# A change to a kernel

A Trainium2 kernel in raw Bass for eight cores. Each change is traced through the code before it is run; then its result is given, and at the end why.

## The inputs

From the reference program:

~~~python
kernel_name = 'mk_macaron_d2_jaxref_r8_d034b1'
~~~

The reference program's inputs, by name, type and shape, before any split over the cores:

~~~text
L0_attn_x: float32 [8, 256, 128]
L0_attn_Wqkv: float32 [384, 128]
L0_attn_Wproj: float32 [128, 128]
L0_attn_bproj: float32 [128]
L0_ffn_norm_g: float32 [128]
L0_ffn_norm_b: float32 [128]
L0_ffn_slot_g: float32 [128]
L0_ffn_slot_b: float32 [128]
L0_ffn_scale: float32 [1]
L0_ffn_slot_embeds: float32 [16, 64, 128]
L0_ffn_Wg: float32 [16, 128, 256]
L0_ffn_bg: float32 [16, 256]
L0_ffn_Wu: float32 [16, 128, 256]
L0_ffn_bu: float32 [16, 256]
L0_ffn_Wd: float32 [16, 256, 128]
L0_ffn_bd: float32 [16, 128]
L1_attn_Wq: float32 [128, 128]
L1_attn_Wk: float32 [128, 128]
L1_attn_Wv: float32 [128, 128]
L1_attn_Wo: float32 [128, 128]
L1_attn_bo: float32 [128]
L1_attn_proj: float32 [16, 32, 8]
L1_ffn_w1_w: float32 [512, 128]
L1_ffn_w1_s: float32 [512]
L1_ffn_w2_w: float32 [512, 128]
L1_ffn_w2_s: float32 [512]
L1_ffn_h1_w: float32 [512, 512]
L1_ffn_h1_s: float32 [512]
L1_ffn_h2_w: float32 [512, 512]
L1_ffn_h2_s: float32 [512]
L1_ffn_w3_w: float32 [128, 512]
L1_ffn_w3_s: float32 [128]
~~~

## The kernel

This version passes the check below. Parts that the changes do not touch are left out, as marked.

~~~python
from contextlib import ExitStack
import concourse.bass as bass
import concourse.mybir as mybir
import numpy as np
ALU = mybir.AluOpType
ACT = mybir.ActivationFunctionType
F32 = mybir.dt.float32
F32R = mybir.dt.float32r
BF16 = mybir.dt.bfloat16
I32 = mybir.dt.int32
AX_X = mybir.AxisListType.X
AX_XY = mybir.AxisListType.XY
P = 128
CORES, SEQ, D = 8, 256, 128
PER = SEQ // P
EXPERTS, SLOTS, FE = 16, 64, 256
NSLOT = EXPERTS * SLOTS
ST = NSLOT // P
BANKS_L = ST // 2
EW = 3 * FE
W_BIAS, W_DOWN, PAIR = 2 * EW, 2 * EW + 2 * FE, 2 * EW + 2 * FE + D
HEADS, HD = 16, 8
FEAT = 32
HF = HEADS * FEAT
FG = HF // P
HG = HEADS // FG
QK_BANKS = ((0, 6), (1, 3))
NORM_BANK = (3, 2, 3, 3)
PHI_BANK = ((0, 1), (4, 5))
VA = HG * HD + HG
HID = 512
HK = HID // P
W12, H1 = 2 * HID, 2 * HID + HK * HID
H2 = H1 + HK * HID
FFW = H2 + HK * D
LOW = H2 // ST
LN_EPS = 1e-5
ATT_EPS = 1e-6
QK_SCALE = HD ** -0.5
MIXTURE_TILES = 13056
SLOT_BANK = (2, 3)
DISP_BANK = (4, 5, 6, 4)
SUM_BANK = (7, 5, 7, 5)
ROWS_BY = ("PPAA", "VVAA")
TOKENS = PER * D
CHECKS = (2, 3, 5, 6)
LEAD = 4
WARM = {"start": 18, "slots": 2, "m0": 10, "la_features": 2, "la_kv": 2, "la_sums": 3, "la": 0, "m1": 10, "f0": 4, "fa_sums": 3, "fa": 8}
STAGES = ("m0", "la", "m1", "f0", "fa", "f1")
BEFORE = dict(zip(STAGES, ("ld",) + STAGES[:-1]))
LN_TOTALS = dict(moments=2 * PER, var=PER, rstd=PER, z=PER, zturned=PER)
MOE_TOTALS = dict(
    LN_TOTALS, zt0=1, zt1=1, affine=1, z_full=1, logits=BANKS_L, max_s=BANKS_L, exp=ST, rz=1, disp_turned=BANKS_L,
    disp_a=BANKS_L // 2, disp_b=BANKS_L // 2, slots=BANKS_L, slots_t=BANKS_L, max_part=PER, max_turned=1, negmax_n=1, shifted=BANKS_L,
    comb=BANKS_L, gate_up=ST, biased=ST, gelu=ST, hmid=ST, hturned=ST, hmid_t=ST, down=ST, eout=ST, combined=PER, zcol=PER)
FFN_TOTALS = dict(
    LN_TOTALS, zhi=PER, zlo=PER, gate=HK, up=HK, silu=HK, mixed=HK, hidden0=HK, hidden1=HK, whole1=HK, whole2=HK, last=PER,
    **{f"{part}{layer}": HK for part in ("hi", "lo") for layer in range(2)})
TOTALS = {"m1": MOE_TOTALS, "f1": FFN_TOTALS}
EARLY = {}
LATE = {}
def columns(table, parts):
    at = 0
    for name, width in parts:
        table[name] = slice(at, at + width)
        at += width
    return at
N_EARLY = columns(EARLY, (("ident", P), ("norm_g", 1), ("norm_b", 1), ("slot_g", 1), ("slot_b", 1), ("scale", 1)))
N_LATE = columns(LATE, (("wqkv", 3 * D), ("wproj", D), ("headmask", D), ("bproj", D), ("bo", D), ("fw", 4 * D),
                        ("wqk_rows", 2 * D), ("proj_bd", HF), ("featmask", VA), ("ffn_s", 4 * HK), ("w3_s", D), ("headcols", HEADS)))
def as32(ap):
    return ap.bitcast(F32)
def build(nc, ins, out):
    with ExitStack() as ctx:
        def sb(name, shape, dtype=F32, scope=ctx):
            return scope.enter_context(nc.sbuf_tensor(name, shape, dtype))
        sems = {}
        def sem(name):
            stage, _, what = name.partition("_")
            if stage in ("m0", "m1", "f0", "f1") and what != "x":
                name = f"{stage[0]}_{what}"
            if name not in sems:
                sems[name] = ctx.enter_context(nc.semaphore(name))
            return sems[name]
        def earlier(name):
            stage, _, what = name.partition("_")
            return TOTALS[stage][what] if stage in TOTALS and what != "x" else 0
        def reached(name, value):
            return sem(name), value + earlier(name)
        class Steps:
            def __init__(self, name):
                self.sem, self.n = sem(name), earlier(name)
            def step(self):
                self.n += 1
                return self.sem, 1
        first = sb("first", [P, TOKENS + N_EARLY])
        x = first[:, 0:TOKENS].rearrange("p (i d) -> p i d", i=PER)
# ... lines 98 to 111 left out
        qk_feat = sb("qk_feat", [P, 2, HF])
        ffw = sb("ffw", [P, FFW])
        ffw_hi = sb("ffw_hi", [P, H2], F32R)
        differs = sb("differs", [P, LOW])
        inexact_sum = sb("inexact_sum", [P, ST])
# ... lines 117 to 125 left out
        z_gained = sb("z_gained", [P, PER, D], F32, moe)
        gate_up = sb("gate_up", [P, LEAD, 2 * FE], F32, moe)
        disp_t = sb("disp_t", [P, ST, SEQ], F32, moe)
        disp = sb("disp", [P, BANKS_L, PER, 2 * P], F32, moe)
# ... lines 130 to 135 left out
        slots_t = sb("slots_t", [P, NSLOT], F32, moe)
        gate = sb("gate", [P, 2, FE], F32, moe)
        hmid = sb("hmid", [P, 2, FE], F32, moe)
        hmid_t = sb("hmid_t", [P, 2, FE], F32, moe)
# ... lines 140 to 164 left out
        fa_o = sb("fa_o", [P, PER, D], F32, fav)
        fa_ot = sb("fa_ot", [P, SEQ], F32, fav)
        fav.close()
        beyond = ExitStack()
        sb("mixture_tiles", [P, MIXTURE_TILES], F32, beyond)
        experts = ExitStack()
        wx = sb("wx", [P, ST, PAIR], F32, experts)
        experts.close()
        ffn = ExitStack()
        fz_hi = sb("fz_hi", [P, SEQ], F32R, ffn)
        fz_lo = sb("fz_lo", [P, SEQ], F32R, ffn)
        silu_out = sb("silu_out", [P, HK, SEQ], F32, ffn)
        act_whole = sb("act_whole", [P, 3, HK, SEQ], F32, ffn)
        act_hi = sb("act_hi", [P, 2, HK, SEQ], F32R, ffn)
        act_lo = sb("act_lo", [P, 2, HK, SEQ], F32R, ffn)
        ffn.close()
        beyond.close()
        ps = ctx.enter_context(nc.psum_tensor("ps", [P, 8, 512], F32))
        block = ctx.enter_context(nc.Block())
        def half(i):
            return slice(i * P, i * P + P)
        def lt(name):
            return late[:, LATE[name]]
        def early_col(name):
            return early[:, EARLY[name]]
        slot_rows = disp[:].rearrange("p k i n -> p (k i n)")[:, 0:NSLOT].rearrange("p (t d) -> p t d", t=ST)
        SH = ST // 2
        def rows_of(h, engine):
            return [h * SH + j for j in range(SH) if ROWS_BY[h][j] == engine]
        @block.sync
        def _(sp):
            for h in range(2):
                sp.dma_start(slot_rows[:, h * SH:h * SH + SH, :].rearrange("p t d -> p (t d)"), ins["slot_embeds"][h])\
                    .then_inc(sem(f"ld_slots{h}"), 16)
            for t in range(ST):
                sp.dma_start(wx[:, t, :], ins["wx"][t]).then_inc(sem(f"ld_pair{t}"), 16)
            sp.dma_start(late[:], ins["late"]).then_inc(sem("ld_late"), 16)
            sp.dma_start(ffw[:], ins["ffw"]).then_inc(sem("ld_ffw"), 16)
            view = out.rearrange("(t p) d -> p t d", p=P)
            sp.wait_ge(sem("f1_x"), 1)
            sp.dma_start(view[:, 0, :], x[:, 0, :]).then_inc(sem("stored"), 16)
            sp.wait_ge(sem("stored"), 16 * PER)
        @block.gpsimd
        def _(pool):
            def reciprocal_deviation(st):
                for i in range(PER):
                    pool.wait_ge(*reached(f"{st}_var", i + 1))
                    pool.tensor_tensor(rstd[st][:, i:i + 1], var[st][:, i:i + 1], half_power[:, 0:1], ALU.pow).then_inc(sem(f"{st}_rstd"), 1)
            def affine_rows(st):
                gain, bias = (norm_rows[:, k * D:k * D + D].unsqueeze(1).broadcast_to([P, PER, D]) for k in range(2))
                if st == "m0":
                    pool.wait_ge(sem("ld_rows"), 16)
                pool.wait_ge(*reached(f"{st}_z", PER))
                pool.tensor_tensor(z_gained[:], z[st][:], gain, ALU.mult).then_inc(sem(f"{st}_affine"), 1)
                pool.wait_ge(*reached(f"{st}_affine", 1))
                pool.tensor_tensor(z_full[:], z_gained[:], bias, ALU.add).then_inc(sem(f"{st}_z_full"), 1)
            def with_bias(st, k, name):
                pool.wait_ge(sem(f"{BEFORE[st]}_x"), PER)
                if k == 0:
                    pool.wait_ge(sem("ld_late"), 16)
                pool.tensor_tensor(x_bias[:, k], x[:], lt(name).unsqueeze(1).broadcast_to([P, PER, D]), ALU.add)\
                    .then_inc(sem(f"{st}_xbias"), 1)
            pool.memset(half_power[:], -0.5).then_inc(sem("pool_const"), 1)
            pool.wait_ge(sem("pool_const"), 1)
            def slot_deviation(h):
                pool.wait_ge(sem("slot_var"), h + 1)
                cut = slice(h * SH, h * SH + SH)
                pool.tensor_tensor(slot_r[:, 1, cut], slot_r[:, 0, cut], half_power[:, 0:SH], ALU.pow).then_inc(sem("slot_rstd"), 1)
            def slot_norms(h):
                pool.wait_ge(sem("slot_shift"), h + 1)
                for t in rows_of(h, "P"):
                    pool.tensor_scalar(slot_rows[:, t, :], slot_rows[:, t, :], slot_r[:, 1, t:t + 1], slot_stat[:, t, 0:1], ALU.mult, ALU.add)\
                        .then_inc(sem(f"slot_normP{h}"), 1)
            slot_deviation(0)
# ... lines 239 to 243 left out
            pool.wait_ge(sem("ld_late"), 16)
            pool.dma_start(ffw_hi[:], ins["ffw"][:, 0:H2]).then_inc(sem("ffw_hi"), 16)
            reciprocal_deviation("la")
            with_bias("la", 0, "bproj")
            pool.wait_ge(sem("w3_half"), 1)
            w3 = ffw[:, H2:].rearrange("p (k d) -> p k d", k=HK)
            pool.wait_ge(sem("ld_ffw"), 16)
            pool.tensor_tensor(w3, w3, w3_half[:].unsqueeze(1).broadcast_to([P, HK, D]), ALU.mult).then_inc(sem("w3_scaled"), 1)
# ... lines 252 to 258 left out
        def _(pe):
            def turn(dst, src):
                return pe.transpose(dst, src, ident)
            def keep_clock(bank, n):
                for _ in range(n):
                    pe.matmul(ps[:, bank, :], zeros[:, 0:P], zeros[:], start=True, stop=True, skip_group_check=True)
            def turn_tokens(st, banks):
                for i in range(PER):
                    pe.wait_ge(*reached(f"{st}_z", i + 1))
                    turn(ps[:, banks[i], 0:P], z[st][:, i, :])\
                        .then_inc(sem(f"{st}_zturned"), 1)
            def turn_slot_rows(h):
                for j in range(SH):
                    who = ROWS_BY[h][j]
                    pe.wait_ge(sem(f"slot_norm{who}{h}"), ROWS_BY[h][:j + 1].count(who))
                    mm = turn(ps[:, SLOT_BANK[h], half(j)], slot_rows[:, h * SH + j, :])
                mm.then_inc(sem("slot_turned"), 1)
            def moe_tensor(st):
# ... lines 277 to 299 left out
                def dispatch_ready(k):
                    pe.wait_ge(*reached(f"{st}_disp_b" if k < 2 else f"{st}_disp_a", k % 2 + 1))
                def turn_dispatch(k):
                    pe.wait_ge(*reached(f"{st}_exp", 2 * k + 2))
                    if k == 3:
                        dispatch_ready(0)
                    for i in range(PER):
                        for h in range(2):
                            mm = turn(ps[:, DISP_BANK[k], i * SEQ + h * P:i * SEQ + h * P + P], disp_t[:, 2 * k + h, half(i)])
                    mm.then_inc(sem(f"{st}_disp_turned"), 1)
                def slots(k):
                    dispatch_ready(k)
                    if k == 0:
                        pe.wait_ge(*reached(f"{st}_z_full", 1))
                    if k >= 2:
                        pe.wait_ge(*reached(f"{st}_slots_t", k - 1))
                    for i in range(PER):
                        mm = pe.matmul(ps[:, SUM_BANK[k], 0:2 * P], z_full[:, i, :], disp[:, k, i, :], start=i == 0, stop=i == PER - 1)
                    mm.then_inc(sem(f"{st}_slots"), 1)
# ... lines 319 to 340 left out
                def gate_and_up(t):
                    pe.wait_ge(*reached(f"{st}_slots_t", BANKS_L if t == 1 else t // 2 + 1))
                    if t >= 2:
                        pe.wait_ge(*reached(f"{st}_biased", t - 1))
                    if st == "m0":
                        pe.wait_ge(sem(f"ld_pair{t}"), 16)
                    for e in range(2):
                        mm = pe.matmul(ps[e * SLOTS:e * SLOTS + SLOTS, 4 + t % 2, :], slots_t[:, t * P + e * SLOTS:t * P + e * SLOTS + SLOTS],
                                       wx[:, t, e * EW:e * EW + 2 * FE], start=True, stop=True)
                    mm.then_inc(sem(f"{st}_gate_up"), 1)
                def turn_hidden(t):
                    pe.wait_ge(*reached(f"{st}_hmid", t + 1))
                    if t < 2:
                        pe.wait_ge(*reached(f"{st}_comb", t + 1))
                    else:
                        pe.wait_ge(*reached(f"{st}_hmid_t", t - 1))
                    for f in range(2):
                        mm = turn(ps[:, t % 2, half(f)], hmid[:, t % 2, half(f)])
                    mm.then_inc(sem(f"{st}_hturned"), 1)
# ... lines 360 to 372 left out
                def combine(t):
                    pe.wait_ge(*reached(f"{st}_eout", t + 1))
                    if t == 0:
                        pe.wait_ge(*reached(f"{st}_comb", BANKS_L))
                        pe.wait_ge(*reached(f"{st}_slots_t", BANKS_L))
                        if st == "m0":
                            pe.wait_ge(sem("twos"), 1)
                    for i in range(PER):
                        mm = pe.matmul(ps[:, 6 + i, 0:D + 1], comb[:, t, half(i)], eout[:, t, 0:D + 1], start=t == 0, stop=t == ST - 1)
                        if t == ST - 1:
                            mm.then_inc(sem(f"{st}_combined"), 1)
# ... lines 384 to 400 left out
            def linear_attention_tensor(st):
                turn_tokens(st, (0, 7))
                pe.wait_ge(sem("ld_late"), 16)
                wqkv = lt("wqkv")
                for k, bank in ((1, 2), (0, 1), (2, 3)):
                    if k == 0:
                        pe.matmul(ps[:, bank, 0:SEQ], wqkv[:, 0:D], la_zt[:], start=True, stop=True).then_inc(sem(f"{st}_queries"), 1)
                        continue
                    for i in range(PER):
                        pe.wait_ge(sem(f"{st}_zt"), i + 1)
                        mm = pe.matmul(ps[:, bank, half(i)], la_zt[:, half(i)], wqkv[:, k * D:k * D + D], start=True, stop=True)
                    mm.then_inc(sem(f"{st}_keys" if k == 1 else f"{st}_values"), 1)
                keep_clock(5, WARM["la_features"])
                pe.wait_ge(sem(f"{st}_kfeat"), 1)
# ... lines 415 to 419 left out
                keep_clock(5, WARM["la_kv"])
                pe.wait_ge(sem(f"{st}_qfeat"), 1)
                pe.wait_ge(sem(f"{st}_kv"), 2)
                for i in range(PER):
                    pe.matmul(ps[:, 4 + i, 0:D + HEADS], la_feat[:, 1, half(i)], la_kv[:], start=True, stop=True).then_inc(sem(f"{st}_sums"), 1)
                keep_clock(6, WARM["la_sums"])
                for i in range(PER):
                    pe.wait_ge(sem(f"{st}_o"), i + 1)
                    turn(ps[:, 2 + i, 0:P], la_o[:, i, :]).then_inc(sem(f"{st}_oturned"), 1)
                for i in range(PER):
                    pe.wait_ge(sem(f"{st}_ot"), i + 1)
                    pe.matmul(ps[:, 7 * i, 0:D], la_ot[:, half(i)], lt("wproj"), start=True, stop=True).then_inc(sem(f"{st}_projected"), 1)
                for k, bank in QK_BANKS:
                    pe.matmul(ps[:, bank, :], lt("wqk_rows")[:, k * D:k * D + D], lt("proj_bd"), start=True, stop=True).then_inc(sem("qk_feat_ps"), 1)
                keep_clock(1, WARM[st])
            def ffn_tensor(st):
                def network(exact):
                    w = ffw_hi if exact else ffw
                    view = (lambda ap: ap) if exact else as32
                    turn_tokens(st, (6, 7))
                    pe.wait_ge(*reached(f"{st}_zhi", PER))
                    for o in range(HK):
                        for bank, block in ((o, o), (4 + o, HK + o)):
                            pe.matmul(ps[:, bank, 0:SEQ], w[:, half(block)], view(fz_hi[:]), start=True, stop=False, skip_group_check=True)
                        pe.wait_ge(*reached(f"{st}_zlo", PER))
                        for bank, block, name in ((o, o, "gate"), (4 + o, HK + o, "up")):
                            pe.matmul(ps[:, bank, 0:SEQ], w[:, half(block)], view(fz_lo[:]), start=False, stop=True, skip_group_check=True)\
                                .then_inc(sem(f"{st}_{name}"), 1)
                    for layer in range(2):
                        def product(k, part, o):
                            at = (W12, H1)[layer] + k * HID + o * P
                            return pe.matmul(ps[:, 4 * layer + o, 0:SEQ], w[:, at:at + P], view(part[:, layer, k, :]),
                                             start=k == 0 and part is act_hi, stop=k == HK - 1 and part is act_lo, skip_group_check=True)
                        first = ((0, "hi"), (0, "lo"), (1, "hi")) if layer == 0 else ((0, "hi"), (1, "hi"), (0, "lo"))
                        for k, name in first + ((1, "lo"), (2, "hi"), (2, "lo")):
                            pe.wait_ge(*reached(f"{st}_{name}{layer}", k + 1))
                            for o in range(HK):
                                if (k, name) == (0, "hi"):
                                    pe.wait_ge(*reached(f"{st}_silu" if layer == 0 else f"{st}_mixed", o + 1))
                                product(k, act_hi if name == "hi" else act_lo, o)
                        pe.wait_ge(*reached(f"{st}_hi{layer}", HK))
                        pe.wait_ge(*reached(f"{st}_lo{layer}", HK))
                        for o in range(HK):
                            product(HK - 1, act_hi, o)
                            product(HK - 1, act_lo, o).then_inc(sem(f"{st}_hidden{layer}"), 1)
                if st == "f0":
                    pe.wait_ge(sem("inexact"), 1)
                    pe.wait_ge(sem("ffw_hi"), 16)
                any_low = pe.value_load(inexact[:], min_val=0, max_val=1)
                with pe.If(any_low != 0):
                    network(False)
                with pe.If(any_low == 0):
                    network(True)
                if st == "f0":
                    pe.wait_ge(sem("w3_scaled"), 1)
                for k in range(HK):
                    pe.wait_ge(*reached(f"{st}_whole2", k + 1))
                    for i in range(PER):
                        mm = pe.matmul(ps[:, i, 0:D], act_whole[:, 2, k, half(i)], ffw[:, H2 + k * D:H2 + k * D + D], start=k == 0, stop=k == HK - 1)
                        if k == HK - 1:
                            mm.then_inc(sem(f"{st}_last"), 1)
                if st != "f1":
                    keep_clock(2, WARM[st])
            def favor_tensor(st):
                fw = lt("fw")
                def transposed(k, tokens, bank):
                    pe.matmul(ps[:, bank, tokens], fw[:, k * D:k * D + D], fa_zt[:, tokens], start=True, stop=True).then_inc(sem(f"{st}_qk"), 1)
                def features(a):
                    pe.matmul(ps[:, 4 + a, :], fa_zt[:, half(a % 2)], qk_feat[:, a // 2, :], start=True, stop=True).then_inc(sem(f"{st}_xw"), 1)
                def norms(k, tiles):
                    for i in tiles:
                        for r in range(2):
                            at = i * P + r * 64
                            mm = pe.matmul(ps[r * 64:r * 64 + 64, NORM_BANK[2 * k + i], i * HEADS:i * HEADS + HEADS], fa_sq[:, k, at:at + 64],
                                           lt("headcols"), start=True, stop=True)
                    mm.then_inc(sem(f"{st}_norms"), 1)
                turn_tokens(st, (6, 7))
                pe.wait_ge(sem(f"{st}_zt"), 1)
                transposed(0, half(0), 0)
                features(0)
# ... lines 500 to 506 left out
                for i in range(PER):
                    mm = pe.matmul(ps[:, 1, half(i)], fa_zt[:, half(i)], fw[:, 2 * D:3 * D], start=True, stop=True)
                mm.then_inc(sem(f"{st}_vrows"), 1)
                norms(0, (1,))
# ... lines 511 to 519 left out
                for i in range(PER):
                    pe.matmul(ps[:, 2, 0:FG * VA], fa_eps[:], va[:, i, :], start=i == 0, stop=False, skip_group_check=True)
                for i in range(PER):
                    pe.wait_ge(sem(f"{st}_exp"), i + 1)
                    for g in range(FG):
                        for r in range(2):
                            at = g * P + r * 64
                            mm = pe.matmul(ps[r * 64:r * 64 + 64, 2, g * VA:g * VA + VA], fa_phi[:, i, at:at + 64],
                                           fa_v[:, i, g, :], start=False, stop=i == PER - 1, skip_group_check=True)
                mm.then_inc(sem(f"{st}_kv_sums"), 1)
                for i in range(PER):
# ... lines 531 to 536 left out
                for i in range(PER):
                    for side in range(2):
                        pe.wait_ge(sem(f"{st}_phit{side}"), i + 1)
                    for g in range(FG):
                        for r in range(2):
# ... lines 542 to 548 left out
                for i in range(PER):
                    pe.wait_ge(sem(f"{st}_ot"), i + 1)
                    pe.matmul(ps[:, 4 + i, 0:D], fa_ot[:, half(i)], fw[:, 3 * D:4 * D], start=True, stop=True).then_inc(sem(f"{st}_projected"), 1)
                keep_clock(3, WARM[st])
            for st in STAGES:
                {"m": moe_tensor, "l": linear_attention_tensor, "f": ffn_tensor}[st[0]](st) if st != "fa" else favor_tensor(st)
        @block.scalar
        def _(act):
            def moe_scalar(st):
                def exponentials(k):
                    act.wait_ge(*reached(f"{st}_max_s", k + 1))
                    for h in range(2):
                        t = 2 * k + h
                        act.activation(disp_t[:, t, :], ps[:, k, h * SEQ:h * SEQ + SEQ], ACT.Exp, bias=negmax_s[:, t:t + 1],
                                       accum_out=zsum_s[:, t:t + 1]).then_inc(sem(f"{st}_exp"), 1)
                def dispatch(k):
                    act.wait_ge(*reached(f"{st}_disp_turned", k + 1))
                    act.copy(disp[:, k].rearrange("p i n -> p (i n)"), ps[:, DISP_BANK[k], :]).then_inc(sem(f"{st}_disp_a"), 1)
                def slots_out(k):
                    act.wait_ge(*reached(f"{st}_slots", k + 1))
                    act.copy(slots_t[:, 2 * k * P:2 * k * P + 2 * P], ps[:, SUM_BANK[k], 0:2 * P]).then_inc(sem(f"{st}_slots_t"), 1)
                def combine_weights(k):
                    act.wait_ge(*reached(f"{st}_shifted", k + 1))
                    act.activation(comb[:, 2 * k:2 * k + 2, :].rearrange("p t n -> p (t n)"), ps[:, k, :], ACT.Exp).then_inc(sem(f"{st}_comb"), 1)
# ... lines 573 to 578 left out
                def slot_norms(h):
                    act.wait_ge(sem("slot_shift"), h + 1)
                    for t in rows_of(h, "A"):
                        act.activation(slot_rows[:, t, :], slot_rows[:, t, :], ACT.Identity, bias=slot_stat[:, t, 0:1], scale=slot_r[:, 1, t:t + 1])\
                            .then_inc(sem(f"slot_normA{h}"), 1)
                def slots_turned_out(h):
                    act.wait_ge(sem("slot_turned"), h + 1)
                    act.activation(slot_t[:, h * 512:h * 512 + 512], ps[:, SLOT_BANK[h], :], ACT.Identity,
                                   bias=slot_col[:, 1:2], scale=slot_col[:, 0:1]).then_inc(sem("slot_t"), 1)
                def tokens_out(i):
                    act.wait_ge(*reached(f"{st}_zturned", i + 1))
                    act.activation(zt[:, half(i)], ps[:, 4 + i, 0:P], ACT.Identity, bias=early_col("norm_b"), scale=early_col("norm_g"))\
                        .then_inc(sem(f"{st}_zt{i}"), 1)
                if st == "m0":
# ... lines 593 to 596 left out
                    slot_norms(1)
                else:
                    tokens_out(0)
                for k in range(BANKS_L):
# ... lines 601 to 607 left out
                for k in range(BANKS_L):
                    combine_weights(k)
                act.preload_act_table(ACT.Gelu)
                def gelu(t):
                    act.wait_ge(*reached(f"{st}_biased", t + 1))
                    if t >= 2:
                        act.wait_ge(*reached(f"{st}_hmid", t - 1))
                    act.activation(gate[:, t % 2, :], gate_up[:, t % LEAD, 0:FE], ACT.Gelu).then_inc(sem(f"{st}_gelu"), 1)
                gelu(0)
                for t in range(ST):
# ... lines 618 to 623 left out
                if st == "m1":
                    act.preload_act_table(ACT.Silu)
                else:
                    act.preload_act_table(ACT.Exp)
            def linear_attention_scalar(st):
                for i in range(PER):
                    act.wait_ge(sem(f"{st}_zturned"), i + 1)
                    act.copy(la_zt[:, half(i)], ps[:, 7 * i, 0:P]).then_inc(sem(f"{st}_zt"), 1)
                act.wait_ge(sem(f"{st}_keys"), 1)
                act.activation(la_exp[:, 0, :], ps[:, 2, 0:SEQ], ACT.Exp).then_inc(sem(f"{st}_kexp"), 1)
                act.wait_ge(sem(f"{st}_queries"), 1)
                act.activation(la_exp[:, 1, :], ps[:, 1, 0:SEQ], ACT.Exp).then_inc(sem(f"{st}_qexp"), 1)
                act.wait_ge(sem(f"{st}_values"), 1)
                act.copy(la_v[:, :, 0:D], ps[:, 3, 0:SEQ].rearrange("p (i c) -> p i c", i=PER)).then_inc(sem(f"{st}_v"), 1)
                for i in range(PER):
                    act.wait_ge(sem(f"{st}_oturned"), i + 1)
                    act.copy(la_ot[:, half(i)], ps[:, 2 + i, 0:P]).then_inc(sem(f"{st}_ot"), 1)
                for k, bank in QK_BANKS:
                    act.wait_ge(sem("qk_feat_ps"), k + 1)
                    act.mul(qk_feat[:, k, :], ps[:, bank, :], QK_SCALE).then_inc(sem("qk_feat"), 1)
            def ffn_scalar(st):
                for i in range(PER):
                    act.wait_ge(*reached(f"{st}_zturned", i + 1))
                    act.copy(fz_hi[:, half(i)], ps[:, 6 + i, 0:P]).then_inc(sem(f"{st}_zhi"), 1)
                scales = lt("ffn_s")
                def silu(o):
                    act.wait_ge(*reached(f"{st}_gate", o + 1))
                    act.activation(silu_out[:, o, :], ps[:, o, 0:SEQ], ACT.Silu, scale=scales[:, o:o + 1]).then_inc(sem(f"{st}_silu"), 1)
                def rounded(o):
                    act.wait_ge(*reached(f"{st}_mixed", o + 1))
                    act.copy(act_hi[:, 0, o, :], act_whole[:, 0, o, :]).then_inc(sem(f"{st}_hi0"), 1)
                for o in range(HK - 1):
                    silu(o)
                rounded(0)
                silu(HK - 1)
                for o in range(1, HK):
                    rounded(o)
                act.preload_act_table(ACT.Gelu)
                for layer in range(2):
                    for o in range(HK):
                        act.wait_ge(*reached(f"{st}_hidden{layer}", o + 1))
                        scale = scales[:, (2 + layer) * HK + o:(2 + layer) * HK + o + 1]
                        if layer == 0:
                            act.activation(act_hi[:, 1, o, :], ps[:, o, 0:SEQ], ACT.Gelu, scale=scale).then_inc(sem(f"{st}_hi1"), 1)
                        act.activation(act_whole[:, layer + 1, o, :], ps[:, 4 * layer + o, 0:SEQ], ACT.Gelu, scale=scale)\
                            .then_inc(sem(f"{st}_whole{layer + 1}"), 1)
                if st == "f0":
                    act.preload_act_table(ACT.Exp)
            def favor_scalar(st):
                for i in range(PER):
                    act.wait_ge(sem(f"{st}_zturned"), i + 1)
                    act.copy(fa_zt[:, half(i)], ps[:, 6 + i, 0:P]).then_inc(sem(f"{st}_zt"), 1)
                for n, (k, tokens, bank) in enumerate(((0, half(0), 0), (0, half(1), 1), (1, slice(0, SEQ), 0))):
                    act.wait_ge(sem(f"{st}_qk"), n + 1)
                    act.activation(fa_sq[:, k, tokens], ps[:, bank, tokens], ACT.Square, scale=QK_SCALE * 0.5 ** 0.5).then_inc(sem(f"{st}_sq"), 1)
                def exponentials(tiles):
                    for a in tiles:
                        act.wait_ge(sem(f"{st}_sub"), a + 1)
                        act.activation(fa_phi[:, a, :], fa_phi[:, a, :], ACT.Exp, scale=rstd[st][:, a % PER:a % PER + 1]).then_inc(sem(f"{st}_exp"), 1)
                for i in range(PER):
                    act.wait_ge(sem(f"{st}_rstd"), i + 1)
                exponentials((0,))
                act.wait_ge(sem(f"{st}_vrows"), 1)
                for i in range(PER):
                    act.mul(fa_v[:, i, :, 0:HG * HD], ps[:, 1, half(i)].rearrange("p (g d) -> p g d", g=FG), rstd[st][:, i:i + 1])\
                        .then_inc(sem(f"{st}_v"), 1)
                exponentials((1,))
                exponentials(range(PER, 2 * PER))
                for i in range(PER):
                    act.wait_ge(sem(f"{st}_phi_turned"), 2 * i + 1)
                    act.activation(fa_phit[:, i, 0:FG // 2].rearrange("p g n -> p (g n)"), ps[:, PHI_BANK[i][0], 0:2 * P], ACT.Identity, bias=fa_eps[:, 0:1])\
                        .then_inc(sem(f"{st}_phit0"), 1)
                act.preload_act_table(ACT.Silu)
                for i in range(PER):
                    act.wait_ge(sem(f"{st}_oturned"), i + 1)
                    act.copy(fa_ot[:, half(i)], ps[:, i, 0:P]).then_inc(sem(f"{st}_ot"), 1)
            for st in STAGES:
                {"m": moe_scalar, "l": linear_attention_scalar, "f": ffn_scalar}[st[0]](st) if st != "fa" else favor_scalar(st)
            act.wait_ge(sem("f1_x"), PER)
            act.dma_start(out.rearrange("(t p) d -> p t d", p=P)[:, 1, :], x[:, 1, :]).then_inc(sem("stored"), 16)
        @block.vector
        def _(dve):
            def normalise(st):
                go = Steps(f"{st}_moments")
                a, b = (1.0 + LN_EPS, LN_EPS * LN_EPS) if st[0] == "m" else (1.0, LN_EPS)
                for i in range(PER):
                    dve.wait_ge(sem(f"{BEFORE[st]}_x"), i + 1)
                    dve.bn_stats(bn[st][:, i, :], x[:, i, :]).then_inc(*go.step())
                    dve.wait_ge(go.sem, go.n)
                    dve.bn_aggr(mom[st][:, i, :], bn[st][:, i, :]).then_inc(*go.step())
                    dve.wait_ge(go.sem, go.n)
                    if st == "fa":
                        dve.tensor_scalar(z[st][:, i, :], x[:, i, :], mom[st][:, i, 0:1], None, ALU.subtract).then_inc(sem(f"{st}_z"), 1)
                    dve.tensor_scalar(var[st][:, i:i + 1], mom[st][:, i, 1:2], a, b, ALU.mult, ALU.add).then_inc(sem(f"{st}_var"), 1)
            def scaled(st):
                for i in range(PER):
                    dve.wait_ge(*reached(f"{st}_rstd", i + 1))
                    dve.tensor_scalar(z[st][:, i, :], x[:, i, :], mom[st][:, i, 0:1], rstd[st][:, i:i + 1], ALU.subtract, ALU.mult)\
                        .then_inc(sem(f"{st}_z"), 1)
            def first_moments():
                go = Steps("m0_moments")
                dve.wait_ge(sem("ld_first"), 16)
                for i in range(PER):
                    dve.bn_stats(bn["m0"][:, i, :], x[:, i, :]).then_inc(*go.step())
                for i in range(PER):
                    dve.wait_ge(go.sem, i + 1)
                    dve.bn_aggr(mom["m0"][:, i, :], bn["m0"][:, i, :]).then_inc(*go.step())
                dve.wait_ge(go.sem, go.n)
                dve.tensor_scalar(var["m0"][:], mom["m0"][:, :, 1], 1.0 + LN_EPS, LN_EPS * LN_EPS, ALU.mult, ALU.add).then_inc(sem("m0_var"), PER)
            def slot_statistics(h):
                dve.wait_ge(sem(f"ld_slots{h}"), 16)
                for t in range(h * SH, h * SH + SH):
                    dve.bn_stats(slot_stat[:, t, 2:8], slot_rows[:, t, :]).then_inc(sem(f"slot_steps{h}"), 1)
            def slot_moments(h):
                for t in range(h * SH, h * SH + SH):
                    dve.wait_ge(sem(f"slot_steps{h}"), t - h * SH + 1)
                    dve.bn_aggr(slot_stat[:, t, 0:2], slot_stat[:, t, 2:8]).then_inc(sem(f"slot_steps{h}"), 1)
                dve.wait_ge(sem(f"slot_steps{h}"), 2 * SH)
                cut = slice(h * SH, h * SH + SH)
                dve.tensor_scalar(slot_r[:, 0, cut], slot_stat[:, cut, 1], LN_EPS, None, ALU.add).then_inc(sem("slot_var"), 1)
            def slots_turned_out(h):
                dve.wait_ge(sem("slot_turned"), h + 1)
                dve.wait_ge(sem("slot_col"), 2)
                dve.tensor_scalar(slot_t[:, h * 512:h * 512 + 512], ps[:, SLOT_BANK[h], :], slot_col[:, 0:1], slot_col[:, 1:2], ALU.mult, ALU.add)\
                    .then_inc(sem("slot_t"), 1)
            def token_out(st, i):
                dve.wait_ge(*reached(f"{st}_zturned", i + 1))
                dve.tensor_scalar(zt[:, half(i)], ps[:, 4 + i, 0:P], early_col("norm_g"), early_col("norm_b"), ALU.mult, ALU.add)\
                    .then_inc(sem(f"{st}_zt{i}"), 1)
            def logit_maximum(st, k):
                dve.wait_ge(*reached(f"{st}_logits", k + 1))
                dve.tensor_reduce(negmax_s[:, 2 * k:2 * k + 2], ps[:, k, :].rearrange("p (t n) -> p t n", t=2), AX_X, ALU.max, negate=True)\
                    .then_inc(sem(f"{st}_max_s"), 1)
            def slot_norms(h):
                dve.wait_ge(sem("slot_shift"), h + 1)
                for t in rows_of(h, "V"):
                    dve.tensor_scalar(slot_rows[:, t, :], slot_rows[:, t, :], slot_r[:, 1, t:t + 1], slot_stat[:, t, 0:1], ALU.mult, ALU.add)\
                        .then_inc(sem(f"slot_normV{h}"), 1)
            def slot_shift(h):
                dve.wait_ge(sem("slot_rstd"), h + 1)
                cut = slice(h * SH, h * SH + SH)
                dve.scalar_tensor_tensor(slot_stat[:, cut, 0], slot_stat[:, cut, 0], -1.0, slot_r[:, 1, cut], ALU.mult, ALU.mult)\
                    .then_inc(sem("slot_shift"), 1)
            def slot_columns():
                dve.wait_ge(sem("ld_first"), 16)
                for k, name in enumerate(("slot_g", "slot_b")):
                    dve.tensor_tensor(slot_col[:, k:k + 1], early_col(name), early_col("scale"), ALU.mult).then_inc(sem("slot_col"), 1)
            def inexact_weights(u):
                if u == 0:
                    dve.wait_ge(sem("ld_ffw"), 16)
                    dve.wait_ge(sem("ffw_hi"), 16)
                else:
                    dve.wait_ge(sem("inexact_sum"), u)
                part = slice(u * LOW, u * LOW + LOW)
                dve.scalar_tensor_tensor(differs[:], ffw[:, part], 1.0, as32(ffw_hi[:, part]), ALU.mult, ALU.not_equal,
                                         accum_out=inexact_sum[:, u:u + 1]).then_inc(sem("inexact_sum"), 1)
            def moe_vector(st):
# ... lines 781 to 816 left out
                def biased(t):
                    if t == 0:
                        dve.wait_ge(*reached(f"{st}_rz", 1))
                    dve.wait_ge(*reached(f"{st}_gate_up", t + 1))
                    if t >= LEAD:
                        dve.wait_ge(*reached(f"{st}_hmid", t - LEAD + 1))
                    dve.scalar_tensor_tensor(gate_up[:, t % LEAD, :], ps[:, 4 + t % 2, :], rz_s[:, t:t + 1], wx[:, t, W_BIAS:W_DOWN], ALU.mult, ALU.add)\
                        .then_inc(sem(f"{st}_biased"), 1)
                def mix(t):
                    dve.wait_ge(*reached(f"{st}_gelu", t + 1))
                    if t >= 2:
                        dve.wait_ge(*reached(f"{st}_hturned", t - 1))
                    dve.tensor_tensor(hmid[:, t % 2, :], gate_up[:, t % LEAD, FE:2 * FE], gate[:, t % 2, :], ALU.mult).then_inc(sem(f"{st}_hmid"), 1)
                def experts_out(t):
                    dve.wait_ge(*reached(f"{st}_down", t + 1))
                    dve.tensor_tensor(eout[:, t, 0:D], ps[:, 2 + t % 2, 0:D], wx[:, t, W_DOWN:PAIR], ALU.add).then_inc(sem(f"{st}_eout"), 1)
                if st == "m1":
                    for u in range(1, ST - len(CHECKS)):
# ... lines 835 to 861 left out
                for i in range(PER):
                    dve.wait_ge(*reached(f"{st}_zcol", i + 1))
                    dve.scalar_tensor_tensor(x[:, i, :], ps[:, 6 + i, 0:D], zcol[:, i:i + 1], x[:, i, :], ALU.mult, ALU.add).then_inc(sem(f"{st}_x"), 1)
            def linear_attention_vector(st):
                def features(k, src):
                    dve.wait_ge(sem(f"{st}_kexp" if k == 0 else f"{st}_qexp"), 1)
                    dve.tensor_scalar(la_min[:, k, :], la_exp[:, k, :], 1.0, None, ALU.min).then_inc(sem(f"{st}_min"), 1)
                    dve.wait_ge(sem(f"{st}_min"), k + 1)
                    dve.scalar_tensor_tensor(la_feat[:, k, :], src, 0.0, la_min[:, k, :], ALU.max, ALU.add)\
                        .then_inc(sem(f"{st}_kfeat" if k == 0 else f"{st}_qfeat"), 1)
                normalise(st)
                dve.wait_ge(sem("ld_late"), 16)
# ... lines 874 to 882 left out
                for i in range(PER):
                    dve.wait_ge(sem(f"{st}_sums"), i + 1)
                    dve.tensor_scalar(la_den[:, i, :], ps[:, 4 + i, D:D + HEADS], ATT_EPS, None, ALU.add).then_inc(*go.step())
                for i in range(PER):
                    dve.wait_ge(go.sem, i + 1)
                    dve.reciprocal(la_den[:, i, :], la_den[:, i, :]).then_inc(*go.step())
                for i in range(PER):
                    dve.wait_ge(go.sem, PER + i + 1)
                    dve.tensor_tensor(la_o[:, i, :].rearrange("p (h d) -> p h d", d=HD), ps[:, 4 + i, 0:D].rearrange("p (h d) -> p h d", d=HD),
                                      la_den[:, i, :].unsqueeze(2).broadcast_to([P, HEADS, HD]), ALU.mult).then_inc(sem(f"{st}_o"), 1)
                dve.wait_ge(sem(f"{st}_xbias"), 1)
                for i in range(PER):
                    dve.wait_ge(sem(f"{st}_projected"), i + 1)
                    dve.tensor_tensor(x[:, i, :], ps[:, 7 * i, 0:D], x_bias[:, 0, i, :], ALU.add).then_inc(sem(f"{st}_x"), 1)
            def ffn_vector(st):
                def low(layer, o, ready):
                    dve.wait_ge(*reached(f"{st}_hi{layer}", o + 1))
                    dve.wait_ge(*reached(f"{st}_{ready}", o + 1))
                    dve.tensor_tensor(act_lo[:, layer, o, :], act_whole[:, layer, o, :], as32(act_hi[:, layer, o, :]), ALU.subtract)\
                        .then_inc(sem(f"{st}_lo{layer}"), 1)
                normalise(st)
                scaled(st)
                for i in range(PER):
                    dve.wait_ge(*reached(f"{st}_zhi", i + 1))
                    dve.tensor_tensor(fz_lo[:, half(i)], ps[:, 6 + i, 0:P], as32(fz_hi[:, half(i)]), ALU.subtract).then_inc(sem(f"{st}_zlo"), 1)
                scales = lt("ffn_s")
                for o in range(HK):
                    dve.wait_ge(*reached(f"{st}_up", o + 1))
                    dve.wait_ge(*reached(f"{st}_silu", o + 1))
                    dve.scalar_tensor_tensor(act_whole[:, 0, o, :], ps[:, 4 + o, 0:SEQ], scales[:, HK + o:HK + o + 1], silu_out[:, o, :],
                                             ALU.mult, ALU.mult).then_inc(sem(f"{st}_mixed"), 1)
                    if o >= 1:
                        low(0, o - 1, "mixed")
                low(0, HK - 1, "mixed")
                for o in range(HK):
                    low(1, o, "whole1")
                for i in range(PER):
                    dve.wait_ge(*reached(f"{st}_last", i + 1))
                    dve.tensor_tensor(x[:, i, :], ps[:, i, 0:D], x[:, i, :], ALU.add).then_inc(sem(f"{st}_x"), 1)
            def favor_vector(st):
                def by_head(ap):
                    return ap.rearrange("p (h m) -> p h m", m=FEAT)
                def maximum(a):
                    dve.wait_ge(sem(f"{st}_xw"), a + 1)
                    dve.tensor_reduce(fa_max[:, a, :], by_head(ps[:, 4 + a, :]), AX_X, ALU.max).then_inc(sem(f"{st}_max"), 1)
                def shift(a):
                    i = a % PER
                    dve.wait_ge(sem(f"{st}_max"), a + 1)
                    dve.wait_ge(sem(f"{st}_norms"), min(a + 1, 3))
                    dve.wait_ge(sem(f"{st}_rstd"), i + 1)
                    dve.scalar_tensor_tensor(fa_shift[:, a, :], ps[:, NORM_BANK[a], i * HEADS:i * HEADS + HEADS], rstd[st][:, i:i + 1],
                                             fa_max[:, a, :], ALU.mult, ALU.add).then_inc(sem(f"{st}_shift"), 1)
                def subtract(a):
                    dve.wait_ge(sem(f"{st}_shift"), a + 1)
                    dve.tensor_tensor(by_head(fa_phi[:, a, :]), by_head(ps[:, 4 + a, :]),
                                      fa_shift[:, a, :].unsqueeze(2).broadcast_to([P, HEADS, FEAT]), ALU.subtract).then_inc(sem(f"{st}_sub"), 1)
                normalise(st)
                dve.memset(fa_v[:, :, :, HG * HD:], 1.0).then_inc(sem("fa_const"), 1)
                dve.memset(fa_eps[:], ATT_EPS).then_inc(sem("fa_const"), 1)
                for tiles in ((0,), (1,), (2, 3)):
                    for step in (maximum, shift, subtract):
                        for a in tiles:
                            step(a)
                dve.wait_ge(sem(f"{st}_kv_sums"), 1)
                dve.tensor_tensor(fa_kv[:], ps[:, 2, 0:FG * VA].rearrange("p (g v) -> p g v", g=FG), lt("featmask").unsqueeze(1).broadcast_to([P, FG, VA]),
                                  ALU.mult).then_inc(sem(f"{st}_kv"), 1)
                go = Steps(f"{st}_divide")
                sums = [ps[:, 6 + i, 0:FG * VA].rearrange("p (g v) -> p g v", g=FG) for i in range(PER)]
                den = [fa_den[:, i, :].rearrange("p (g h) -> p g h", g=FG) for i in range(PER)]
                for i in range(PER):
                    dve.wait_ge(sem(f"{st}_phi_turned"), 2 * i + 2)
                    dve.tensor_scalar(fa_phit[:, i, FG // 2:].rearrange("p g n -> p (g n)"), ps[:, PHI_BANK[i][1], 0:2 * P], ATT_EPS, None, ALU.add)\
                        .then_inc(sem(f"{st}_phit1"), 1)
                for i in range(PER):
                    dve.wait_ge(sem(f"{st}_sums"), i + 1)
                    dve.tensor_scalar(den[i], sums[i][:, :, HG * HD:], ATT_EPS * FEAT, None, ALU.add).then_inc(*go.step())
                    dve.wait_ge(go.sem, go.n)
                    dve.reciprocal(fa_den[:, i, :], fa_den[:, i, :]).then_inc(*go.step())
                    dve.wait_ge(go.sem, go.n)
                    dve.tensor_tensor(fa_o[:, i, :].rearrange("p (g h d) -> p g h d", g=FG, h=HG),
                                      sums[i][:, :, 0:HG * HD].rearrange("p g (h d) -> p g h d", h=HG),
                                      den[i].unsqueeze(3).broadcast_to([P, FG, HG, HD]), ALU.mult).then_inc(sem(f"{st}_o"), 1)
                dve.wait_ge(sem(f"{st}_xbias"), 1)
                for i in range(PER):
                    dve.wait_ge(sem(f"{st}_projected"), i + 1)
                    dve.tensor_tensor(x[:, i, :], ps[:, 4 + i, 0:D], x_bias[:, 1, i, :], ALU.add).then_inc(sem(f"{st}_x"), 1)
            for st in STAGES:
                {"m": moe_vector, "l": linear_attention_vector, "f": ffn_vector}[st[0]](st) if st != "fa" else favor_vector(st)
def arrange(a):
    f = np.float32
# ... lines 973 to 1005 left out
def kernel(**inputs):
# ... lines 1007 to 1014 left out
    ins = {k[3:]: nc.dram_tensor(k, v.shape, F32, kind="ExternalInput").ap() for k, v in maps[0].items()}
    out = nc.dram_tensor("out_0", (SEQ, D), F32, kind="ExternalOutput").ap()
# ... lines 1017 to 1020 left out
~~~

## The check

Each version is built for the chip and then run in the instruction-level simulator with its race detector on. The run must end, and the outputs must be finite and agree with the reference within bounds. A version can fail by a data race, a semaphore race, a deadlock, NaN or inf, wrong values, a read of memory that it has not written, or a refusal by the build. The simulator fills memory that was never written with NaN and refuses most reads of bytes that still belong to an earlier tile.

## Change 1, to the kernel above

~~~diff
--- before.py
+++ after.py
@@ -183,6 +183,8 @@
         block = ctx.enter_context(nc.Block())
         def half(i):
             return slice(i * P, i * P + P)
+        def hidden(layer, o):
+            return ps[:, 4 * layer + o, SEQ * (1 - layer):SEQ * (2 - layer)]
         def lt(name):
             return late[:, LATE[name]]
         def early_col(name):
@@ -438,24 +440,26 @@
                     view = (lambda ap: ap) if exact else as32
                     turn_tokens(st, (6, 7))
                     pe.wait_ge(*reached(f"{st}_zhi", PER))
-                    for o in range(HK):
-                        for bank, block in ((o, o), (4 + o, HK + o)):
-                            pe.matmul(ps[:, bank, 0:SEQ], w[:, half(block)], view(fz_hi[:]), start=True, stop=False, skip_group_check=True)
+                    for pair in range(HK // 2):
+                        for o in (2 * pair, 2 * pair + 1):
+                            for bank, block in ((o, o), (4 + o, HK + o)):
+                                pe.matmul(ps[:, bank, 0:SEQ], w[:, half(block)], view(fz_hi[:]), start=True, stop=False, skip_group_check=True)
                         pe.wait_ge(*reached(f"{st}_zlo", PER))
-                        for bank, block, name in ((o, o, "gate"), (4 + o, HK + o, "up")):
-                            pe.matmul(ps[:, bank, 0:SEQ], w[:, half(block)], view(fz_lo[:]), start=False, stop=True, skip_group_check=True)\
-                                .then_inc(sem(f"{st}_{name}"), 1)
+                        for o in (2 * pair, 2 * pair + 1):
+                            for bank, block, name in ((o, o, "gate"), (4 + o, HK + o, "up")):
+                                pe.matmul(ps[:, bank, 0:SEQ], w[:, half(block)], view(fz_lo[:]), start=False, stop=True, skip_group_check=True)\
+                                    .then_inc(sem(f"{st}_{name}"), 1)
                     for layer in range(2):
                         def product(k, part, o):
                             at = (W12, H1)[layer] + k * HID + o * P
-                            return pe.matmul(ps[:, 4 * layer + o, 0:SEQ], w[:, at:at + P], view(part[:, layer, k, :]),
+                            return pe.matmul(hidden(layer, o), w[:, at:at + P], view(part[:, layer, k, :]),
                                              start=k == 0 and part is act_hi, stop=k == HK - 1 and part is act_lo, skip_group_check=True)
                         first = ((0, "hi"), (0, "lo"), (1, "hi")) if layer == 0 else ((0, "hi"), (1, "hi"), (0, "lo"))
                         for k, name in first + ((1, "lo"), (2, "hi"), (2, "lo")):
                             pe.wait_ge(*reached(f"{st}_{name}{layer}", k + 1))
                             for o in range(HK):
-                                if (k, name) == (0, "hi"):
-                                    pe.wait_ge(*reached(f"{st}_silu" if layer == 0 else f"{st}_mixed", o + 1))
+                                if (k, name) == (0, "hi") and layer == 1:
+                                    pe.wait_ge(*reached(f"{st}_mixed", o + 1))
                                 product(k, act_hi if name == "hi" else act_lo, o)
                         pe.wait_ge(*reached(f"{st}_hi{layer}", HK))
                         pe.wait_ge(*reached(f"{st}_lo{layer}", HK))
@@ -652,20 +656,19 @@
                 def rounded(o):
                     act.wait_ge(*reached(f"{st}_mixed", o + 1))
                     act.copy(act_hi[:, 0, o, :], act_whole[:, 0, o, :]).then_inc(sem(f"{st}_hi0"), 1)
-                for o in range(HK - 1):
+                silu(0)
+                for o in range(1, HK):
                     silu(o)
-                rounded(0)
-                silu(HK - 1)
-                for o in range(1, HK):
-                    rounded(o)
+                    rounded(o - 1)
+                rounded(HK - 1)
                 act.preload_act_table(ACT.Gelu)
                 for layer in range(2):
                     for o in range(HK):
                         act.wait_ge(*reached(f"{st}_hidden{layer}", o + 1))
                         scale = scales[:, (2 + layer) * HK + o:(2 + layer) * HK + o + 1]
                         if layer == 0:
-                            act.activation(act_hi[:, 1, o, :], ps[:, o, 0:SEQ], ACT.Gelu, scale=scale).then_inc(sem(f"{st}_hi1"), 1)
-                        act.activation(act_whole[:, layer + 1, o, :], ps[:, 4 * layer + o, 0:SEQ], ACT.Gelu, scale=scale)\
+                            act.activation(act_hi[:, 1, o, :], hidden(0, o), ACT.Gelu, scale=scale).then_inc(sem(f"{st}_hi1"), 1)
+                        act.activation(act_whole[:, layer + 1, o, :], hidden(layer, o), ACT.Gelu, scale=scale)\
                             .then_inc(sem(f"{st}_whole{layer + 1}"), 1)
                 if st == "f0":
                     act.preload_act_table(ACT.Exp)
~~~

### Trace

1. The hunks in order.
- `hidden(layer, o)` is new: `ps[:, 4 * layer + o, SEQ * (1 - layer):SEQ * (2 - layer)]`. With SEQ = 256, layer 0 gives bank o, columns 256:512, and layer 1 gives bank 4+o, columns 0:256.
- In `network`, gate and up are issued two blocks at a time, on banks 0-7 columns 0:256, with semaphores `gate`, `up` and waits on `zlo`.
- `product` writes to `hidden(layer, o)`. The layer-0 wait on `{st}_silu` goes; the layer-1 wait on `mixed` stays.
- In `ffn_scalar` the order becomes silu 0, silu 1, rounded 0, silu 2, rounded 1, silu 3, rounded 2, rounded 3.
- The two layer Gelu reads use `hidden`.

2. Shapes and bounds. HK = HID // P = 4. Layer 0, o = 3: bank 3, columns 256:512, ending exactly at the bank's 512 fp32. Layer 1, o = 3: bank 7, columns 0:256. Each product is 256 fp32 wide and stays in one bank. The Gelu reads use the same slices into `act_hi[:, 1, o, :]` and `act_whole[:, layer + 1, o, :]`, both 256 wide. Operand kinds are as before, so this place is legal.

3. Pairing: can a gate/up matmul now hit a bank whose turned token is still being read? `turn_tokens(st, (6, 7))` puts tokens in banks 6 and 7, read by ACT for `fz_hi` and by DVE for `fz_lo`. Pair 0 writes banks 0, 4, 1, 5 after `zhi` reaches PER, then waits for `zlo` at PER = 2. Only afterwards does pair 1 write banks 2, 6, 3, 7. The increments of `zlo` belong to the DVE reads of banks 6 and 7, so `pe.wait_ge(*reached(f"{st}_zlo", PER))` closes it. Banks 1 and 5 are now written before that wait; their previous readers are in the stage before, whose `x` had to be complete before `z` and therefore `zhi`.

4. Accumulation bits in the gate groups. Gate o uses bank o and up o uses bank 4+o, so two groups open in a pair occupy four different banks: 0, 4, 1, 5, then 2, 6, 3, 7. No `start=True` clears another open group. Counts: `gate` and `up` each get 4 increments per pass, in order 0, 1, 2, 3, matching HK in `FFN_TOTALS`.

5. The new start in the shared bank. `product(0, act_hi, o)` has start=True and writes bank o columns 256:512 while bank o columns 0:256 hold gate o. The start clears bits over the whole bank and leaves the data. Gate o's last matmul was issued earlier on the same queue, and nothing accumulates onto the numbers of gate o again, so they survive. Later products (k = 0 lo up to k = 3 lo) add in columns 256:512 only. Values come out right as far as accumulation goes.

6. ACT and DVE order: does the new interleaving cycle? ACT silu(0) needs gate 1, silu(1) needs gate 2. `rounded(0)` needs mixed 1, and DVE o = 0 needs up 1 and silu 1: available. silu(2) needs gate 3. `rounded(1)` needs mixed 2; DVE o = 1 needs silu 2, produced by silu(1). Then `low(0, 0, "mixed")` needs hi0 = 1, given by rounded(0). DVE o = 2 needs silu 3, from silu(2), then low(0, 1) needs hi0 = 2, from rounded(1). Last: silu(3), mixed 4, rounded(2), low(0, 2), rounded(3), low(0, 3). PE has issued all gate and up work before it waits for `hi0`. There is no cycle.

7. The removed wait: what now orders the layer-0 writes in bank o after ACT's reading of gate o? Formerly `pe.wait_ge(*reached(f"{st}_silu" ..., o + 1))` came before product(0, hi, o). The condition now has `and layer == 1`, so the only wait before products 0..3 is `pe.wait_ge(*reached(f"{st}_{name}{layer}", k + 1))`, i.e. hi0 >= 1.
- The first increment of `hi0` is rounded(0), placed after silu(0) and silu(1) on ACT's strict FIFO. rounded(0) waits on mixed 1, which covers silu(0). silu(1) precedes it on the queue; o = 1 is at best covered by queue order.
- For o = 2: silu(2) is issued after rounded(0). It reads `ps[:, 2, 0:SEQ]`. PE, released by hi0 = 1, runs product(0, hi, 2), which writes `ps[:, 2, 256:512]`. No semaphore runs from silu(2) to that matmul.
- For o = 3: silu(3) comes after rounded(1), later still, and reads bank 3 while product(0, hi, 3) writes it.
Could another wait cover it? The next PE wait is lo0 >= 1. DVE issues low(0, 0) after mixed 2, which needs only silu 2 in count, that is silu(1). It comes after the four products anyway. Nothing orders these.

8. Do disjoint columns make that harmless? The bytes differ: columns 0:256 against 256:512. The Trainium skill's PSUM page says the hardware does not arbitrate: a TensorE write with a ScalarE access in the same bank and 32-partition quadrant raises `PSUM_COLLISION`, whether or not the columns are disjoint, and the colliding reads mostly return wrong data. Its rule is to guard by bank × quadrant, not by address. Both accesses here cover all 128 partitions, hence all four quadrants. The check lists a PSUM bank conflict among data races. The kernel's layout is consistent with this: `transposed` puts half(1) in bank 1 rather than beside half(0) in bank 0, and `NORM_BANK = (3, 2, 3, 3)` keeps tile 1's norms out of the bank that shift(0) reads.

9. Timing, to see whether the overlap really occurs. After rounded(0) finishes, ACT starts silu(2) at once if gate 3 has come. Per the skill's ScalarE formula, with one pointer operand for scale, 256 elements take about 280 + 213 ns, near 490 ns. PE meanwhile receives hi0 = 1 and issues two products of 256 columns (roughly 110-215 ns each by the isolated-gap formula) before bank 2. Product 2 thus falls within or very near silu(2). Bank 3's read comes later than rounded(1), while PE goes straight on to bank 3, then to the `lo` and k = 1 products, which also write banks 2 and 3. Product (1, hi) needs hi0 = 2, from rounded(1), and then runs beside silu(3) in bank 3 as well. The overlap is likely in practice, in f0 and again in f1.

10. Remaining places. Layer 1: the wait on `mixed` o+1 stays, so bank 4+o is written only after DVE has read up o. Layer-0 Gelu reads wait on `hidden0`, o+1, which is posted by the final product of bank o. While ACT reads bank 0, PE is writing banks 1-3, as separate banks. The `last` matmuls use banks 0 and 1 after whole2 = 1, later on ACT than all layer-0 reads. These close. The change does not touch the omitted parts of the moe, favor and linear-attention functions.

11. Weighing. Accumulation, counts and progress hold. The fault met first is in f0: product(0, hi, 2) and (0, hi, 3) write banks 2 and 3 with no ordering against silu(2) and silu(3). Wrong values would only follow from that collision. The forecast is a data race of the PSUM bank kind; the remaining doubt is whether the detector treats disjoint columns of one bank as a conflict.

Verdict before the run: it fails with a data race (chance of passing: 17 in 100).

### Result

The version failed with a data race.

~~~text
PsumBankConflict: PSUM bank conflict (core 0): PE WRITE(ps) and the earlier Activation READ(ps) both use PSUM bank 2, partitions 0-31, and nothing orders them: the earlier instruction is Activation instruction #93 and engine PE is only synchronized with Activation instructions through #92.
Prior Instruction I-1430 : ACT Activation wait:S[f_gate]>=3 out=[dt.float32@silu_out_set+512:[[1024, 128], [1, 256]]] in=[dt.float32@ps_set+1024:[[4096, 128], [1, 256]], 0, dt.float32@late_set+2214:[[2372, 128], [1, 1]], 0] func=ActivationFunctionType.Silu  update:S[f_silu]++1
Current Instruction I-782 :  PE Matmult out=[dt.float32@ps_set+1280:[[4096, 128], [1, 256]]] in=[dt.float32r@act_hi_set:[[2048, 128], [1, 256]], dt.float32r@ffw_hi_set+1280:[[5120, 128], [1, 128]]] start_tensor_calc=True stop_tensor_calc=False tile_size=(128, 128) tile_position=(0, 0) 
~~~

## Trying a fix

Step 7 found this. I-1430 is silu(2), reading bank 2 from 1024; I-782 is product(0, act_hi, 2), writing from 1280. PE knows Activation only through #92, not #93. The layer-0 `silu` wait must return for each o, which covers bank 3 too.

~~~diff
--- before.py
+++ after.py
@@ -459,6 +459,6 @@
                             pe.wait_ge(*reached(f"{st}_{name}{layer}", k + 1))
                             for o in range(HK):
-                                if (k, name) == (0, "hi") and layer == 1:
-                                    pe.wait_ge(*reached(f"{st}_mixed", o + 1))
+                                if (k, name) == (0, "hi"):
+                                    pe.wait_ge(*reached(f"{st}_silu" if layer == 0 else f"{st}_mixed", o + 1))
                                 product(k, act_hi if name == "hi" else act_lo, o)
                         pe.wait_ge(*reached(f"{st}_hi{layer}", HK))
~~~

Each bank's first layer-0 product now follows its own silu read, and later products follow on the PE queue. The paired issue, `hidden` columns and interleaved ACT order stay. The wait for silu 4 could cycle, but silu(3) needs only gate 4 and, through rounded(1), mixed 2; all gate and up work is issued before. Layer 1, the Gelu reads and `last` keep their orderings, so a hidden second fault is unlikely. Chance of passing: 93 in 100.

The patched version passed the check.

The run confirms that the restored `silu` wait orders each bank's first layer-0 product; no chip was run. The patch cures the fault: bank 3's pair is closed as bank 2's is. The try says that the wait must return for each `o`, which is more than the fault needs. For `o` = 0 and 1 the wait for `hi0` at 1 already suffices, since `rounded(0)` posts it after `silu(0)` and `silu(1)` on ACT's in-order queue. Only `o` = 2 and 3 need the `silu` wait. It gives up the early start of the products for o = 2 and 3 beside `silu(2)` and `silu(3)`, and holds everything behind them on the PE queue. The paired issue and the interleaved ACT order stay. The patched run contains them and the column move together; no run tested any of them alone.

## Why change 1 failed

The Trainium skill's PSUM page gives the rule: two engines that access one bank and 32-partition quadrant need an order between them, even on disjoint columns. It reports `PSUM_COLLISION` and mostly wrong reads, so on a chip an overlap would raise that error and could give silu wrong data. Before the change, `rounded(0)` came after `silu(2)`, so the wait for `hi0` at 1 already covered banks 0 to 2, and bank 3 depended on the layer-0 wait on `{st}_silu` at `o + 1`. The change dropped that wait and also moved `silu(2)` behind `rounded(0)`, which left bank 2 open as well as bank 3. Moving the product to columns 256:512 could not replace it.

The trace in hindsight. The forecast was right, by the right cause. Step 7 decided it: no increment between `silu(2)` and the layer-0 product for o = 2 reaches PE. Step 8 supplied the bank rule, and the result settles the doubt left in step 11: disjoint columns of one bank do count as a conflict. The patched version, which restores the wait whose removal step 7 examined, passed.

Two sentences of the trace are wrong, neither decisive. Step 8 says the check lists a PSUM bank conflict among data races, but the printed check names only data races; that a bank conflict counts as one is shown by the result. Step 4 speaks of two groups open in a pair, but four are open, gate and up of two blocks, in the four banks that it names.

Step 9's PE times rest on a guess, since the gap formula comes from bf16 matmuls and these operands are f32r or, in the other arm, fp32; the verdict does not need them. Step 7's bank 3 pair is not named by the message. Step 10 sets the omitted functions aside without their lines.

To carry over. When a matmul's output moves to other columns of the same PSUM bank and a wait is dropped as no longer needed, check by bank and quadrant that every earlier read or write by another engine is still ordered before the matmul. Where a semaphore that a compute instruction of the accessing engine increments is to give that order, check that its increment still comes after the access on that engine's queue.
